# A change to a kernel

A Trainium2 kernel in raw Bass. Each change is traced through the code before it is run; then its result is given, and at the end why.

## The kernel

This version passes the check below. Parts that the changes do not touch are left out, as marked.

~~~python
import concourse.bass as bass
from concourse import mybir
from contextlib import ExitStack
def gnn_two_layer_kernel(nc: bass.Bass, A: dict, out: bass.AP, debug=False):
    F32 = mybir.dt.float32
    I32 = mybir.dt.int32
    BF16 = mybir.dt.bfloat16
    U16 = mybir.dt.uint16
    ALU = mybir.AluOpType
    ACT = mybir.ActivationFunctionType
    X_AXIS = mybir.AxisListType.X
    ds = bass.ds
    P = 128
    N, D = A["x"].shape
    E = A["src"].shape[0]
    H = A["edge_attr_8"].shape[1]
    DH = D // H
    NRBF = A["edge_attr_20"].shape[1]
    C = A["L1_gnn_W_in2f_s"].shape[0]
    FD = A["L0_gnn_W1"].shape[1]
    KT = D // P
    FT = FD // P
    NT = -(-N // P)
    NP = NT * P
    NH = NP // 2
    ROWS = [min(P, N - P * t) for t in range(NT)]
    TILE_PIECES = sum(1 + (r % 16 > 0) for r in ROWS)
    EP = next(p for p in range(P, 0, -1) if E % p == 0)
    EC = E // EP
    EDGE_PIECES = 1 + (EP % 16 > 0)
    TW = (P // 2, P)
    NB = tuple(-(-N // w) for w in TW)
    CHS = tuple((lambda n: n + -n % 4)((E + b * (P - 1)) // P) for b in NB)
    CH0, CH = CHS
    PAIRS = CH0 // 2
    NBM = max(NB)
    W0 = 3 + H
    W1 = 6
    FW = 4 * C
    EG = EC // 4
    JOBS = [(kind, g, 0) for g in range(2) for kind in "TH"]
    for g in range(EG):
        more = g + 2 < EG
        JOBS += [("W", g, 0), ("W", g, 1)] + [("T", g + 2, 0)] * more + [("W", g, 2), ("W", g, 3)] + [("H", g + 2, 0)] * more
    FIRST_GROUPS = 4
    FIRST_JOBS = 4 + 6 * FIRST_GROUPS - 1
    VALUE_JOBS, EARLY_JOBS, LAST_JOBS = FIRST_JOBS + 10, FIRST_JOBS + 12, 6
    WS = 6
    SW = W1 + FW
    SR = 14
    PADS = -(-(CH * P - E) // P)
    WR = 32
    XR = 6
    QB = 10
    MXB = -(-PAIRS // QB)
    QUADS0 = CH0 // 4
    LR = 3
    SU = 2 * NT
    MR = 4
    VR = 22
    PENALTY = 1e30
    EPS = 1e-5
    LOG2 = 0.6931471805599453
    Y0 = (4.0 * 3.141592653589793) ** -0.5
    Y1 = (3.0 / (4.0 * 3.141592653589793)) ** 0.5
    RC = C ** -0.5
    R2F = (2 * C) ** -0.5
    NCOMP = 8
    COMP_SCALE = [Y0 * RC * R2F] + [Y1 * RC * R2F] * 3 + [Y1 * RC * R2F * 3 ** -0.5] + [Y0 * RC * R2F] * 3
    C_OA, C_T, C_OB, C_V = 0, 1, 4, 5
    assert VR % 2 == 0 and CH0 % 8 == 0 and MR <= 4 and CH0 % 4 == 0 and CH % 4 == 0 and EC % 4 == 0 and PAIRS * H <= 512 and D == 4 * C and NCOMP * NT * C > 4096 >= 6 * NT * C
    ctx = ExitStack()
    with ctx:
        def sb(name, shape, dt=F32):
            return ctx.enter_context(nc.sbuf_tensor(name, shape, dt))
        def dram(name, shape, dt=F32):
            return nc.dram_tensor(name, shape, dt, kind="ExternalOutput" if debug else "Internal")
        s_table = dram("s_table", [N * N, H])
        v_table = dram("v_table", [N, D])
        SLOTS_END = (CH0 * P, E + PADS * P)
        slots_dram = [dram(f"slots{k}_dram", [SLOTS_END[k] + P + (P - EP) * EC, (W0, SW)[k]]) for k in range(2)]
        x_table = dram("x_table", [N, D])
        w_table = dram("w_table", [EC, P, FW])
        def region(tensor):
            at = [0]
            def carve(width, dt=F32, parts=P):
                words = width if dt != BF16 else width // 2
                a = tensor[0:parts, at[0]:at[0] + words]
                at[0] += words
                assert at[0] <= tensor.shape[1], (at[0], tensor.shape)
                return a if dt == F32 else a.bitcast(dt)
            return carve
        X = sb("X", [P, NT, D])
        H0 = sb("H0", [P, NT * D])
        HN = sb("HN", [P, NT * D])
        BIG = sb("BIG", [P, KT * NP + 2 * FT * D])
        HT, PART1, PART2 = BIG[:, 0:KT * NP], BIG[:, KT * NP:KT * NP + FT * D], BIG[:, KT * NP + FT * D:]
        ARENA = sb("ARENA", [P, FT * NP])
        WO = sb("WO", [P, KT, D])
# ... lines 100 to 104 left out
        w2 = PART2.rearrange("p (f n) -> p f n", f=FT)
        gelu_t = ARENA[:, :].rearrange("p (f n) -> p f n", f=FT)
        F20_AT = FT * D - EC * NRBF
        heads = sb("heads", [P, EC, W1])
        W1_PIECES, W2_PIECES = FD // D, 6
        carve = region(PART2[:, 0:F20_AT])
# ... lines 111 to 121 left out
        cum = carve(NBM * EC, parts=EP).rearrange("p (t c) -> p t c", c=EC)
        carve = region(PART2[:, 0:F20_AT])
        OTf = carve(PAIRS * P, BF16)
        cm3_all = carve(PAIRS * 6 * H, BF16)
# ... lines 126 to 128 left out
        cm_t = carve(PAIRS * 3 * H, BF16).rearrange("p (c q h) -> p c q h", q=3, h=H)
        carve = region(ARENA)
        qk_t = carve(2 * KT * NP).rearrange("p (b n) -> p b n", b=2 * KT)
        s_buf = [carve(NH * H), carve(NH * H), HN[:, :]]
        v_homes = [ARENA[:, n * D:(n + 1) * D] for n in (0, 1, 2, 3, 4, 5, 6, 7)]
        assert NH * H == NT * D
        v_homes += [ARENA[:, n * D:(n + 1) * D] for n in (8, 17, 18, 19)]
        v_homes += [home[:, n * D:(n + 1) * D] for home in (HT, HN) for n in range(NT)]
        assert len(v_homes) >= VR and NT * D + 6 * D + 2 * H * P + 2 * H * PAIRS <= 17 * D and FT * NP == 20 * D and KT * NP == NT * D
        carve = region(ARENA[:, NT * D + 7 * D:NT * D + 10 * D])
        one_hots = carve(LR * 2 * P, BF16).rearrange("p (w i n) -> p w i n", w=LR, i=2)
        pen = carve(LR * 2 * P, BF16).rearrange("p (w n) -> p w n", w=LR)
        lg3 = carve(LR * 4 * 32, BF16).rearrange("p (w u k) -> p w u k", w=LR, u=4)
        lg_t = carve(LR * P, BF16).rearrange("p (w n) -> p w n", w=LR)
        lg_rest = carve(4 * H).rearrange("p (u h) -> p u h", u=4)
        msgs = ARENA[:, NT * D + 4 * D:NT * D + (4 + MR) * D].rearrange("p (m n) -> p m n", m=MR)
        v_st = PART1[:, KT * 3 * D:].rearrange("p (u n) -> p u n", u=4)
        new_tile = ARENA[:, NT * D + 6 * D + 2 * H * P:][:, 0:2 * H * PAIRS].rearrange("p (w n) -> p w n", w=2)
        assert 2 * H * PAIRS <= 4 * D
        WP = sb("WP", [P, 2 * EP + 3 * FW])
        carve = region(WP)
        f20_t = carve(2 * EP, parts=4 * NRBF).rearrange("p (r n) -> p r n", r=2)
        w_st = [carve(FW) for _ in range(3)] + [w_st2[:, n * FW:(n + 1) * FW] for n in range(3)]
        SMALL = 4 * KT + FT + 2 * KT + 1
        assert len(w_st) == WS
        carve = region(WO[:, :, :].rearrange("p k n -> p (k n)"))
        hid = [carve(4 * EP + P - EP) for _ in range(2)]
        z_both = sb("z_both", [P, 2, 4 * EP])
        za = [carve(4 * EP), z_both[:, 0, :]]
        zr = [carve(4 * EP), z_both[:, 1, :]]
        w_first = [PART1[:, KT * 3 * D + n * FW:KT * 3 * D + (n + 1) * FW] for n in range(4)]
        w_first += [ARENA[:, 2 * KT * NP + n * FW:2 * KT * NP + (n + 1) * FW] for n in range(8)]
        w_first += [w_st[0], w_st[1], w_st[2], ARENA[:, 2 * KT * NP + 8 * FW:2 * KT * NP + 9 * FW]]
        assert len(w_first) == 4 * FIRST_GROUPS and len(w_first) % WS == 4
        xin, xin_t, xst = gelu_t[:, 0:4, :], gelu_t[:, 4:8, :], gelu_t[:, 8:12, :]
        assert C == P
        carve = region(ARENA)
        M = carve(3 * 7 * C).rearrange("p (w m f) -> p w m f", w=3, m=7)
        xg = carve(XR * 4 * C).rearrange("p (w j f) -> p w j f", w=XR, j=4)
        AGG_END = 3 * 7 * C + XR * 4 * C
        agg1 = ARENA[:, 0:NT * NCOMP * C].rearrange("p (t m f) -> p t m f", t=NT, m=NCOMP)
        assert NT * NCOMP * C <= AGG_END
        kept = [PART2[:, n * 2 * C:(n + 1) * 2 * C] for n in range(FT * D // (2 * C))]
        kept += [ARENA[:, AGG_END + n * 2 * C:AGG_END + (n + 1) * 2 * C] for n in range((FT * NP - AGG_END) // (2 * C))]
        carve = region(PART2)
        agg_t = carve(NCOMP * NP).rearrange("p (m n) -> p m n", m=NCOMP)
        carve = region(ARENA[:, AGG_END:])
        s_z = carve(NP)
        s_e = carve(NP)
        s_t = carve(NP)
        v_t = carve(3 * NP).rearrange("p (i n) -> p i n", i=3)
        keyi = sb("keyi", [EP, 2, EC], I32)
        zer = sb("zer", [P, CH0])
        small = sb("small", [P, 2, 4, NBM])
        small_i = sb("small_i", [P, 2, NBM], I32)
        start = sb("start", [P, 2, NBM])
        offs = sb("offs", [P, 2, NBM])
        pos_all = sb("pos", [P, 2, EC], I32)
        pos = pos_all[0:EP, :, :]
# ... lines 188 to 193 left out
        SLOTS = sb("SLOTS", [P, max(CH0 * W0, 2 * SW)])
        slots0 = SLOTS[:, 0:CH0 * W0].rearrange("p (c w) -> p c w", w=W0)
        keys = sb("keys", [P, CH])
        pad_n = sb("pad_n", [P, PADS])
        pad_at = sb("pad_at", [P, 2, PADS])
# ... lines 199 to 210 left out
        apart = sb("apart", [P, 1])
        iota_b = sb("iota_b", [P, P], BF16)
        cols = sb("cols", [P, SMALL])
        lnp = cols[:, 0:4 * KT].rearrange("p (i k) -> p i k", i=4)
        b1col = cols[:, 4 * KT:4 * KT + FT]
        qk_bias = cols[:, 4 * KT + FT:SMALL - 1]
        bf1 = cols[:, SMALL - 1:SMALL]
        MAXIMA = sb("MAXIMA", [P, 2 * SW])
        cmax_all, mc_all = MAXIMA[:, 0:H * PAIRS], MAXIMA[:, SW:SW + H * PAIRS]
        cmax = cmax_all.rearrange("p (h c) -> p h c", h=H)
        mc = mc_all.rearrange("p (h c) -> p h c", h=H)
        assert H * PAIRS <= SW
        kept += [MAXIMA[:, n * 2 * C:(n + 1) * 2 * C] for n in range(2 * SW // (2 * C))]
        def homes(*places):
            return [home[:, n * SW:(n + 1) * SW] for home, count in places for n in range(count)]
        pad_rows = WP[:, 2 * SW:3 * SW]
        stage_kept = homes((SLOTS, 2), (MAXIMA, 2), (WP, 2))
        stage_early = homes((ARENA[:, FT * NP - 8 * SW:], 8))
        stage_late = homes((WO[:, :, :].rearrange("p k n -> p (k n)"), 3), (HN, 4)) + [pad_rows]
        assert len(stage_kept) + len(stage_early) == len(stage_kept) + len(stage_late) == SR and 8 * SW <= 8 * NP
        O = sb("O", [P, 4, P])
        small_rows = O[0:SMALL, 0, :]
        ident_b = sb("ident_b", [P, P], BF16)
        ident = sb("ident", [P, P])
        ones = sb("ones", [P, P])
# ... lines 236 to 250 left out
        w_homes = [home[:, n * SW:(n + 1) * SW] for home in
                   (WO[:, :, :].rearrange("p k n -> p (k n)"), HN, H0, BIG[:, 0:KT * NP + FT * D])
                   for n in range(home.shape[1] // SW)]
        assert len(w_homes) >= WR - 1 and CH % XR == 0
        w_homes += [WP[:, n * SW:(n + 1) * SW] for n in range(3)]
        assert len(w_homes) >= WR and WR % 8 == 0 and CH - WR <= len(kept)
        PS = ctx.enter_context(nc.psum_tensor("PS", [P, 8, 512], F32))
        def pair(b):
            return PS[:, b:b + 2, :].rearrange("p b n -> p (b n)")
        VB = (6, 0, 2)
        def v_bank(t):
            return (0, 2, 4, 1, 3)[t]
        def OB(t):
            return (4, 5, 6, 7, 1)[t]
        def pieces(rows):
            whole = rows - rows % 16
            return [(a, b) for a, b in ((0, whole), (whole, rows)) if a < b]
        sems = {}
        def S(name):
            if name not in sems:
                sems[name] = ctx.enter_context(nc.semaphore(name))
            return sems[name]
        class Chain:
            def __init__(self, eng, name):
                self.eng, self.sem, self.n = eng, S(name), 0
            def __call__(self, ins):
                self.n += 1
                ins.then_inc(self.sem, 1)
                self.eng.wait_ge(self.sem, self.n)
            def mark(self, ins):
                self.n += 1
                ins.then_inc(self.sem, 1)
                return self.n
        class LoopChain:
            def __init__(self, eng, name, per):
                self.eng, self.sem, self.per, self.n, self.base = eng, S(name), per, 0, 0
            def turn(self, i):
                self.i, self.n = i, 0
            def __call__(self, ins):
                self.n += 1
                ins.then_inc(self.sem, 1)
                self.eng.wait_ge(self.sem, self.base + self.i * self.per + self.n)
            def mark(self, ins):
                self.n += 1
                ins.then_inc(self.sem, 1)
                return self.base + self.i * self.per + self.n
        QK_ORDER = [b for j in range(KT) for b in (j, KT + j)]
        QK_BANKS = (4, 6, 2)
        def s_psum(u, j):
            return PS[:, 2 * j:2 * j + 2, 0:NH]
        def s_pair(u, j):
            return s_buf[u % 3].rearrange("p (n h) -> p h n", h=H)[:, 2 * j:2 * j + 2, :]
        def stored_s(u):
            return 16 * sum(1 + (ROWS[w // 2] % 16 > 0) for w in range(u % 3, u + 1, 3))
        def half_col(i, z):
            return half_of[:, i, z:z + 1]
        def mx_rows(b):
            return logit[:, 2 * QB * b:2 * min(QB * (b + 1), PAIRS), :]
        MAX_AT = [1] + [7 + 6 * n for n in range(MXB - 2)]
        def mx_bank(b):
            return 6 + b % 2
        def v_buf(c):
            return v_homes[c % VR]
        def w_job(g, j):
            return 4 * g + j
        def w_stored(b):
            return 16 * len([c for c in range(EC) if c % WS // 2 == b])
        def w_out(c):
            return w_first[c] if c < len(w_first) else w_st[c % WS]
        def first_stored(eng):
            for b in range(WS // 2):
                eng.wait_ge(S(f"st_w{b}"), 16 * len([c for c in range(len(w_first)) if c % WS // 2 == b]))
        def w_buf(c):
            return w_homes[c % WR]
        def w_landed(c):
            return S(f"w_in{c % WR // 8}"), 16 * len([n for n in range(CH) if n // WR <= c // WR and n % WR // 8 == c % WR // 8])
        def w_part(c):
            return w_buf(c)[:, W1:SW]
        def unit(c, i):
            return w_buf(c)[:, 3 + i:4 + i]
        def stage(c):
            n = c % SR
            if n < len(stage_kept):
                return stage_kept[n]
            return (stage_early if c // SR < 2 else stage_late)[n - len(stage_kept)]
        def staged(c):
            return S(f"staged{c % SR // 2}"), 32 * (c // SR + 1)
        def scattered(c):
            return S(f"scattered1_{c % SR // 2}"), 32 * (c // SR + 1)
        def x_landed(c):
            return S(f"x_in{c % XR // 2}"), 32 * (c // XR + 1)
        def vector_kept(c):
            return (kept[c] if c + WR < CH else w_part(c)[:, 0:2 * C]).rearrange("p (i f) -> p i f", i=2)
        def value_jobs(t):
            a, b = [FIRST_JOBS + (VALUE_JOBS - FIRST_JOBS) * (t + n) // NT for n in range(2)]
            return range(a, b)
        def quad_jobs(k, half):
            a, b = [EARLY_JOBS + (2 * k + half + n) * (LAST_AT - EARLY_JOBS) // (2 * QUADS0) for n in range(2)]
            return range(a, b)
        LAST_AT = len(JOBS) - LAST_JOBS
        assert all(kind == "W" for kind, _, _ in JOBS[LAST_AT:])
        def v_landed(c):
            return S(f"v_in{c % VR // 2}"), 32 * (c // VR + 1)
        WO_STEPS = [("att", 0), ("att", 1), ("att", 2), ("norm", 0), ("att", 3), ("norm", 1), ("att", 4),
# ... lines 355 to 358 left out
        def _(sp):
# ... lines 360 to 385 left out
            for k in range(KT):
                sp.dma_start(wqkv[:, k, 2 * D:], wqkv_dram[k, :, 2 * D:]).then_inc(S("ld_wv"), 16)
            sp.dma_start(brow[:, 2 * D:], A["L0_gnn_bqkv"][2 * D:].rearrange("(a n) -> a n", a=1).to_broadcast([P, D])).then_inc(S("ld_brow"), 16)
            def store_filters(jobs):
                for n in jobs:
                    kind, g, j = JOBS[n]
                    if kind != "W":
                        continue
                    c = w_job(g, j)
                    sp.wait_ge(S("job_sb"), n + 1)
                    sp.dma_start(w_table[c, :, :], w_out(c)).then_inc(S(f"st_w{c % WS // 2}"), 16)
# ... lines 397 to 406 left out
            for t in range(NT):
                sp.wait_ge(S("v_rows"), t + 1)
                for a, b in pieces(ROWS[t]):
                    sp.dma_start(v_table[P * t + a:P * t + b, :], v_st[a:b, t % 4, :]).then_inc(S("st_v"), 16)
            sp.dma_start(brow[:, 2 * D:], A["L1_gnn_bf2"][0:FW].rearrange("(a n) -> a n", a=1).to_broadcast([P, FW])).then_inc(S("ld_b2rows"), 16)
            store_filters(range(FIRST_JOBS, EARLY_JOBS))
            sp.wait_ge(S("st_v"), 16 * TILE_PIECES)
# ... lines 414 to 428 left out
            def stage_columns(columns):
                for c in columns:
                    if c >= SR and c % 2 == 0:
                        sp.wait_ge(*scattered(c - SR))
                    if c == 2 * SR + len(stage_kept):
                        sp.wait_ge(S("wo_mm"), NT)
                        sp.wait_ge(S("tr_ps"), len(WO_STEPS))
                        sp.wait_ge(S("padded"), 16 * PADS)
                    sp.dma_start(stage(c)[:, W1:SW], w_table[c, :, :]).then_inc(staged(c)[0], 16)
# ... lines 438 to 451 left out
            for c in range(CH):
                if c == 16:
                    sp.wait_ge(*x_landed(1))
                if c >= WR:
                    sp.wait_ge(S("read_done"), c - WR + 1)
                    sp.wait_ge(S("agg1_mm"), c - WR + 1)
                sp.dma_start(w_buf(c), slots_dram[1][c * P:(c + 1) * P, :]).then_inc(S(f"w_in{c % WR // 8}"), 16)
            sp.dma_start(keys[:, :], slots_dram[1][0:CH * P, 0:1].rearrange("(c p) w -> p (c w)", p=P),
                         allow_slow_non_contiguous=True).then_inc(S("keyed"), 16)
# ... lines 461 to 466 left out
        def _(pool):
# ... lines 468 to 561 left out
            for c in range(CH):
                pool.wait_ge(*w_landed(c))
                if c >= XR:
                    pool.wait_ge(S("read_done"), c - XR + 1)
                pool.indirect_dma_start(
                    out=xg[:, c % XR, :, :].rearrange("p j f -> p (j f)"), out_offset=None, in_=x_table[:, :],
                    in_offset=bass.IndirectOffsetOnAxis(ap=w_buf(c)[:, 1:2].bitcast(I32), axis=0)
                ).then_inc(S(f"x_in{c % XR // 2}"), 16)
        @block.scalar
        def _(act):
# ... lines 572 to 588 left out
            def sqrt_var(k):
                act.wait_ge(S("ln_stats"), k)
                act.wait_ge(S("consts"), 7)
                link(act.activation(std[:, :], mv[:, :, 1], ACT.Ln, bias=eps[:, :]))
                act.activation(rstd[:, :], std[:, :], ACT.Exp, scale=-0.5).then_inc(S("ln_std"), 1)
            def evac_ht(g, first, done, total, scale_bias):
                for k in range(g):
                    act.wait_ge(S(first), k + 1)
                    kw = scale_bias(k)
                    act.activation(ht[:, k, :], pair(2 * (k % 2))[:, 0:NP], ACT.Identity, **kw).then_inc(S(done), 1)
            waiting = []
            def logarithm(g):
                act.wait_ge(S("z_exp"), g + 1)
                act.activation(za[g % 2], za[g % 2], ACT.Ln, bias=1.0).then_inc(S("z_ln"), 1)
            def filter_jobs(jobs):
                for n in jobs:
# ... lines 605 to 608 left out
                    if kind == "T":
                        act.activation(f20_t[:, g % 2, :], bank[0:4 * NRBF, 0:EP], ACT.Copy).then_inc(S("job_sb"), 1)
                    elif kind == "H":
                        if g >= 2:
# ... lines 613 to 615 left out
                        act.wait_ge(link.sem, abs_done)
                        act.activation(za[g % 2], za[g % 2], ACT.Exp, scale=-1.0).then_inc(S("z_exp"), 1)
                        waiting.append(g)
                    else:
# ... lines 620 to 639 left out
            for n, b in enumerate(QK_ORDER):
                act.wait_ge(S("qk_mm"), n + 1)
                act.activation(qk_t[:, b, :].rearrange("p (a n) -> p a n", a=2),
                               PS[:, QK_BANKS[n % 3]:QK_BANKS[n % 3] + 2, 0:NH], ACT.Identity, bias=qk_bias[:, b:b + 1],
                               scale=float(D) ** -0.5 if b < KT else 1.0).then_inc(S("qk_sb"), 1)
            act.wait_ge(S("edge_consts"), 1)
            act.wait_ge(S("head_half"), 1)
# ... lines 647 to 652 left out
            for u in range(SU):
                if u >= 3:
                    act.wait_ge(S(f"st_s{u % 3}"), stored_s(u - 3))
                for j in range(0, KT, 2):
                    act.wait_ge(S("s_mm"), KT * u + j + 1)
                    act.activation(s_pair(u, j), s_psum(u, j), ACT.Copy).then_inc(S("s_sb_a"), 1)
            def quad_out(k):
                w = k % LR
                act.wait_ge(S("lgt_ps"), k + 1)
                act.activation(OTf[:, 2 * k * P:2 * (k + 1) * P], PS[:, 4 + k % 2, 0:2 * P], ACT.Copy)
                if k >= LR:
                    act.wait_ge(S("mask_t"), 2 * (k - LR + 1))
                act.activation(pen[:, w, :], PS[:, 4 + k % 2, 0:2 * P], ACT.Identity, bias=minus_pen[:, :], scale=PENALTY
                               )
                act.activation(lg_t[:, w, :], PS[:, 4 + k % 2, 2 * P:3 * P], ACT.Copy).then_inc(S("lgt_sb"), 1)
            act.preload_act_table_set("natural_log_exp_and_others")
            filter_jobs(range(FIRST_JOBS, EARLY_JOBS))
# ... lines 670 to 679 left out
            act.wait_ge(S("maxima"), 2)
            act.activation(cm3[P // 2:, :, 1], cm_t[P // 2:], ACT.Copy).then_inc(S("cm_sb"), 1)
            for b in range(MXB):
                act.wait_ge(S("shifted"), b + 1)
                act.activation(mx_rows(b), mx_rows(b), ACT.Exp).then_inc(S("exp_done"), 1)
            def sqrt_tile(k, t):
                act.wait_ge(S("tile_stats"), NT * (k - 3) + t + 1)
                act.activation(std[:, t:t + 1], mv[:, t, 1:2], ACT.Sqrt, bias=eps[:, :]).then_inc(S("tile_std"), 1)
            for n, (what, t) in enumerate(WO_STEPS):
# ... lines 689 to 693 left out
                if what == "att":
                    ins = act.activation(dst, block_t, ACT.Copy)
                else:
                    for k in range(KT):
                        ins = act.activation(dst[:, k, :], block_t[:, k, :], ACT.Identity,
                                             scale=lnp[:, 2, k:k + 1], bias=lnp[:, 3, k:k + 1])
                ins.then_inc(S("tr_sb"), 1)
            for f in range(FT):
# ... lines 702 to 708 left out
            def store_rows(t):
                act.wait_ge(S("x_rows"), t + 1)
                for a, b in pieces(ROWS[t]):
                    act.dma_start(x_table[P * t + a:P * t + b, :].rearrange("p (j f) -> p j f", j=4),
                                  xst[a:b, :, t * P:(t + 1) * P]).then_inc(S("st_x"), 16)
            for t in range(NT):
                sqrt_tile(4, t)
                act.wait_ge(S("t4_ps"), t + 1)
                act.activation(xin_t[:, :, t * P:(t + 1) * P], PS[:, t, :].rearrange("p (j n) -> p j n", j=4), ACT.Relu
                               ).then_inc(S("xt_sb"), 1)
                if t:
                    store_rows(t - 1)
            store_rows(NT - 1)
            def dot_first(c):
                act.wait_ge(*x_landed(c))
                if c >= 3:
                    act.wait_ge(S("agg1_mm"), c - 2)
                act.activation(M[:, c % 3, 4, :], xg[:, c % XR, 1, :], ACT.Copy, scale=unit(c, 0)).then_inc(S("dot_a"), 1)
            def key_distance(c):
                act.wait_ge(*w_landed(c))
                return link.mark(act.activation(O[:, c % 4, :], iota_n[:, :], ACT.Abs, bias=w_buf(c)[:, 0:1], scale=-1.0))
            def one_hot(c, distance):
                act.wait_ge(link.sem, distance)
                act.activation(O[:, c % 4, :], O[:, c % 4, :], ACT.Relu, bias=1.0, scale=-1.0).then_inc(S("oh3_act"), 1)
            distance = key_distance(1)
            dot_first(0)
            one_hot(1, distance)
            for c in range(CH):
                if c + 1 < CH:
                    dot_first(c + 1)
                if c % 2 and c + 2 < CH:
                    distance = key_distance(c + 2)
                act.wait_ge(S("t_done"), c + 1)
                for i in range(3):
                    ins = act.activation(M[:, c % 3, 1 + i, :], M[:, c % 3, 6, :], ACT.Copy, scale=unit(c, i))
                ins.then_inc(S("tu_done"), 1)
                if c % 2 and c + 2 < CH:
                    one_hot(c + 2, distance)
            act.wait_ge(S("agg1_closed"), 1)
            for t in range(0, NT, 4):
                n = min(2, NT - t)
                act.activation(agg1[:, t:t + n, C_OB:C_OB + 2, :],
                               PS[:, 5 + t // 2, 0:2 * C * n].rearrange("p (t m f) -> p t m f", t=n, m=2), ACT.Copy
                               ).then_inc(S("agg1_half"), 1)
            for t in range(1, NT, 2):
                act.activation(agg1[:, t, 0:4, :], PS[:, t, :].rearrange("p (m f) -> p m f", m=4), ACT.Copy
                               ).then_inc(S("agg_sb"), 1)
            act.wait_ge(S("agg1_closed"), 2)
            for t in range(0, NT, 4):
                n = min(2, NT - t)
                act.activation(agg1[:, t:t + n, C_V + 1:C_V + 3, :],
                               PS[:, 5 + t // 2, 0:2 * C * n].rearrange("p (t m f) -> p t m f", t=n, m=2), ACT.Copy
                               ).then_inc(S("agg_sb"), 1)
            link(act.activation(std[:, 0:1], eps[:, :], ACT.Exp))
            for m in range(0, NCOMP, 2):
                act.wait_ge(S("t5_ps"), m + 1)
                act.activation(agg_t[:, m, :], pair(2 * (m % 4))[:, 0:NP], ACT.Copy, scale=COMP_SCALE[m]
                               ).then_inc(S("at_sb_a"), 1)
            act.wait_ge(S("sz_mm"), 1)
            act.activation(s_z.rearrange("p (a n) -> p a n", a=2), PS[:, 4:6, 0:NH], ACT.Copy).then_inc(S("sz"), 1)
            act.wait_ge(S("s_abs"), 1)
            link(act.activation(s_t[:, :], s_e[:, :], ACT.Exp))
            act.activation(s_e[:, :], s_t[:, :], ACT.Ln, bias=1.0).then_inc(S("sz"), 1)
        @block.vector
        def _(dve):
# ... lines 774 to 835 left out
            def chunk_tiles(k):
                chunk = iota_c if k else iota_m
                link(dve.tensor_scalar(tilef[:, k, :], chunk[:, :], start[:, k, 1:2], None, ALU.is_ge))
                for t in range(2, NB[k]):
                    link(dve.scalar_tensor_tensor(out=tilef[:, k, :], in0=chunk[:, :], scalar=start[:, k, t:t + 1],
                                                  in1=tilef[:, k, :], op0=ALU.is_ge, op1=ALU.add))
                if k == 0:
                    link(dve.tensor_copy(out=tilei[:, 0, :], in_=tilef[:, 0, :]))
                    link(dve.tensor_scalar(tilei[:, 0, :], tilei[:, 0, :], 1, None, ALU.arith_shift_right))
                    dve.tensor_copy(out=tile_p[:, :], in_=tilei[:, 0, :]).then_inc(S("tiles"), 1)
                else:
                    dve.tensor_copy(out=tilei[:, k, :], in_=tilef[:, k, :]).then_inc(S("tiles"), 1)
# ... lines 848 to 852 left out
            H_AT = [n for n, (kind, _, _) in enumerate(JOBS) if kind == "H"]
            def hidden(g):
                dve.wait_ge(S("z_ln"), g + 1)
                dve.scalar_tensor_tensor(out=hid[g % 2][:, 0:4 * EP], in0=za[g % 2], scalar=-LOG2, in1=zr[g % 2], op0=ALU.add, op1=ALU.add
                                         ).then_inc(S("h_sb"), 1)
            def hidden_of(jobs):
                for g in range(FIRST_GROUPS + 1, EG):
                    if min(H_AT[g] + 4, LAST_AT - 1) in jobs:
                        hidden(g)
            def row_stats(src):
                for t in range(NT):
                    link(dve.bn_stats(stats[:, t, :], src[:, t, :]))
                    ins = dve.bn_aggr(mv[:, t, :], stats[:, t, :])
                    if t < NT - 1:
                        link(ins)
                    if (src is X, t) in ((True, 1), (False, 3)):
                        hidden(0 if src is X else 3)
                ins.then_inc(S("ln_stats"), 1)
                hidden(1 if src is X else 4)
# ... lines 872 to 919 left out
            def slot_data():
                dve.wait_ge(S("ld_slots0"), 16)
                link(dve.tensor_copy(out=gidx[:, 2, :], in_=slots0[:, :, :].bitcast(I32)[:, :, 2]))
                dve.sem_inc(S("slots_ready"), 1)
                link(dve.scalar_tensor_tensor(out=local_w[:, :], in0=tilef[:, 0, :], scalar=float(-TW[0]),
                                              in1=slots0[:, :, 0], op0=ALU.mult, op1=ALU.add))
                link(dve.scalar_tensor_tensor(out=local[:, :], in0=tile_p[:, :], scalar=float(-P), in1=slots0[:, :, 0],
                                              op0=ALU.mult, op1=ALU.add))
                link(dve.tensor_copy(out=gidx[:, 0, :], in_=slots0[:, :, :].bitcast(I32)[:, :, 1]))
                dve.sem_inc(S("slots_ready"), 1)
# ... lines 930 to 959 left out
            def tile_edges(z):
                if z == 0:
                    link(dve.memset(new_tile, 1.0))
                rows = slice(z * P // 2, (z + 1) * P // 2)
                first = tilef[rows, 0, z:CH0:2]
                for w in range(2):
                    link(dve.tensor_tensor(out=edge[rows, w, :, 1 - w:PAIRS - w],
                                           in0=first[:, 1:PAIRS].unsqueeze(1).to_broadcast([P // 2, H, PAIRS - 1]),
                                           in1=first[:, 0:PAIRS - 1].unsqueeze(1).to_broadcast([P // 2, H, PAIRS - 1]),
                                           op=ALU.not_equal))
            def scale_edges():
                dve.tensor_scalar(new_tile, new_tile, -PENALTY, None, ALU.mult)
                link(dve.tensor_tensor(out=apart[:, :], in0=tilef[:, 0, CH0 - 2:CH0 - 1], in1=tilef[:, 0, CH0 - 1:CH0],
                                       op=ALU.not_equal))
                link(dve.tensor_scalar(apart[:, :], apart[:, :], -PENALTY, None, ALU.mult))
            def onehots(k):
                w = k % LR
                if k >= LR:
                    dve.wait_ge(S("lgt_ps"), k - LR + 1)
                for u in range(4):
                    c = 4 * k + u
                    ins = dve.tensor_scalar(one_hots[:, w, u // 2, u % 2 * P // 2:(u % 2 + 1) * P // 2], iota_b[:, 0:P // 2],
                                            local_w[:, c:c + 1], None, ALU.is_equal)
                ins.then_inc(S("oh_done"), 1)
# ... lines 984 to 996 left out
            def chunk_max(c):
                dve.wait_ge(S("mask_t"), c + 1)
                dve.tensor_reduce(out=cmax[:, :, c], in_=pair(2 * (c % 2)).rearrange("p (h n) -> p h n", h=H),
                                  axis=X_AXIS, op=ALU.max).then_inc(S("max_done"), 1)
# ... lines 1001 to 1037 left out
            def shift_logits(b):
                width = min(QB, PAIRS - QB * b)
                dve.wait_ge(S("mx_mm"), QB * b + width)
                mx = PS[:, mx_bank(b), 0:width * 6 * H].rearrange("p (e q h) -> p q e h", q=3, h=H)
                for part in range(2):
                    link(dve.tensor_tensor(out=mx_rows(b), in0=mx_rows(b), in1=mx[:, part], op=ALU.subtract))
                dve.tensor_tensor(out=mx_rows(b), in0=mx_rows(b), in1=mx[:, 2], op=ALU.subtract).then_inc(S("shifted"), 1)
            shift_logits(0)
            def add_bias(columns):
                for c in columns:
                    dve.wait_ge(*staged(c))
                    dve.tensor_copy(out=stage(c)[:, 0:W1].bitcast(U16), in_=heads[:, c, :].bitcast(U16))
                    rows_c = stage(c)[0:EP, W1:SW]
                    dve.scalar_tensor_tensor(out=rows_c, in0=brow[0:EP, 2 * D:], scalar=rcut[0:EP, c:c + 1], in1=rows_c,
                                             op0=ALU.mult, op1=ALU.add).then_inc(S("biased"), 1)
# ... lines 1053 to 1076 left out
            for t in range(NT):
                dve.tensor_tensor(out=hn[:, t, :].rearrange("p (h d) -> p h d", h=H),
                                  in0=PS[:, t, :].rearrange("p (h d) -> p h d", h=H),
                                  in1=den[:, 0, t * H:(t + 1) * H].unsqueeze(2).to_broadcast([P, H, DH]),
                                  op=ALU.mult).then_inc(S("att_sb"), 1)
            def tile_stats(k, src, t):
                link(dve.bn_stats(stats[:, t, :], src))
                dve.bn_aggr(mv[:, t, :], stats[:, t, :]).then_inc(S("tile_stats"), 1)
            def tile_rstd(k, t):
                dve.wait_ge(S("tile_std"), NT * (k - 3) + t + 1)
                link(dve.reciprocal(rstd[:, t:t + 1], std[:, t:t + 1]))
# ... lines 1088 to 1102 left out
            def tile_out(t):
                dve.wait_ge(S("w2_mm"), t + 1)
                link(dve.tensor_tensor(out=X[:, t, :], in0=PS[:, t, :], in1=X[:, t, :], op=ALU.add))
                tile_stats(4, X[:, t, :], t)
            def tile_input(t):
                at = slice(t * P, (t + 1) * P)
                tile_rstd(4, t)
                for dst, src in ((xin[:, 0, at], X[:, t, 0:C]),
                                 (xin[:, 1:4, at], X[:, t, C:D].rearrange("p (c i) -> p i c", i=3))):
                    ins = dve.tensor_scalar(dst, src, mv[:, t, 0:1], rstd[:, t:t + 1], ALU.subtract, ALU.mult)
                ins.then_inc(S("hn4"), 1)
            def tile_projected(t):
                dve.wait_ge(S("xin_mm"), t + 1)
                dve.tensor_copy(out=xst[:, :, t * P:(t + 1) * P], in_=PS[:, t, :].rearrange("p (j n) -> p j n", j=4)
                                ).then_inc(S("x_rows"), 1)
# ... lines 1118 to 1121 left out
                if t:
                    tile_projected(t - 1)
                add_bias(range(min(EC - 14 + 5 * t, EC), min(EC - 9 + 5 * t, EC)))
            tile_projected(NT - 1)
            def one_hot(c, key):
                dve.tensor_scalar(O[:, c % 4, :], iota_n[:, :], key, None, ALU.is_equal).then_inc(S("oh3_done"), 1)
            def filters(c):
                return w_part(c).rearrange("p (b f a) -> p a b f", b=2, a=2)
            def keep_vectors(c):
                dve.wait_ge(S("m_done"), c + 1)
                dve.tensor_tensor(out=vector_kept(c), in0=xg[:, c % XR, 2:4, :],
                                  in1=filters(c)[:, 1, 1:2, :].to_broadcast([P, 2, C]), op=ALU.mult).then_inc(S("read_done"), 1)
            for c in range(CH):
                W = filters(c)
                x = xg[:, c % XR, :, :]
                m = M[:, c % 3, :, :]
                u = [unit(c, i) for i in range(3)]
                dve.wait_ge(*x_landed(c))
                if c >= 3:
                    dve.wait_ge(S("agg1_mm"), c - 2)
                dve.tensor_tensor(out=m[:, 0:7:6, :], in0=W[:, 0, :, :], in1=x[:, 0:1, :].to_broadcast([P, 2, C]), op=ALU.mult
                                  ).then_inc(S("t_done"), 1)
                dve.wait_ge(S("dot_a"), c + 1)
                dve.scalar_tensor_tensor(out=m[:, 4, :], in0=x[:, 2, :], scalar=u[1], in1=m[:, 4, :],
                                         op0=ALU.mult, op1=ALU.add).then_inc(S("dot"), 1)
                if c:
                    keep_vectors(c - 1)
                dve.wait_ge(S("dot"), 2 * c + 1)
                dve.scalar_tensor_tensor(out=x[:, 0, :], in0=x[:, 3, :], scalar=u[2], in1=m[:, 4, :],
                                         op0=ALU.mult, op1=ALU.add).then_inc(S("dot"), 1)
                if c % 2 == 0:
                    one_hot(c, w_buf(c)[:, 0:1])
                dve.wait_ge(S("dot"), 2 * c + 2)
                dve.tensor_tensor(out=m[:, 4:6, :], in0=W[:, 1, :, :], in1=x[:, 0:2, :], op=ALU.mult).then_inc(S("m_done"), 1)
            keep_vectors(CH - 1)
            dve.wait_ge(S("agg1_closed"), 1)
            dve.tensor_copy(out=agg1[:, 2:4, C_OB:C_OB + 2, :], in_=PS[:, 6, :].rearrange("p (t m f) -> p t m f", t=2, m=2)
                            ).then_inc(S("agg1_half"), 1)
            dve.wait_ge(S("keyed"), 16)
            for c in range(4):
                one_hot(c, keys[:, c:c + 1])
            for t in range(0, NT, 2):
                dve.tensor_copy(out=agg1[:, t, 0:4, :], in_=PS[:, t, :].rearrange("p (m f) -> p m f", m=4)
                                ).then_inc(S("agg_sb"), 1)
            for c in range(4, CH):
                dve.wait_ge(S("agg2_mm"), c - 3)
                one_hot(c, keys[:, c:c + 1])
            dve.wait_ge(S("agg1_closed"), 2)
            dve.tensor_copy(out=agg1[:, 2:4, C_V + 1:C_V + 3, :], in_=PS[:, 6, :].rearrange("p (t m f) -> p t m f", t=2, m=2)
                            ).then_inc(S("agg_sb"), 1)
            for m in range(1, NCOMP, 2):
                dve.wait_ge(S("t5_ps"), m + 1)
                dve.tensor_scalar(agg_t[:, m, :], pair(2 * (m % 4))[:, 0:NP], COMP_SCALE[m], None, ALU.mult
# ... lines 1175 to 1194 left out
        def _(pe):
            pe.wait_ge(S("consts"), 7)
            def bucket_sums(k):
                pe.wait_ge(S("counts"), k + 1)
                nb = NB[k]
                pe.matmul(PS[:, 0, 0:nb], tri[0:EP, :], cum[:, 0:nb, EC - 1], start=True, stop=True)
                pe.matmul(PS[:, 0, nb:2 * nb], ones[0:EP, :], cum[:, 0:nb, EC - 1], start=True, stop=True
                          ).then_inc(S("prefix"), 1)
# ... lines 1203 to 1219 left out
            def filter_jobs(jobs):
                for n in jobs:
                    job_out(n)
# ... lines 1223 to 1226 left out
            def transposes(groups, ready, done, freed, src, banks):
                pe.wait_ge(S(ready), NT)
                for k in range(groups):
                    if k >= 2:
                        pe.wait_ge(S(freed), k - 1)
                    for t in range(NT):
                        ins = pe.transpose(pair(banks[k % 2])[:, t * P:(t + 1) * P], src(k, t), ident[:, :])
                    ins.then_inc(S(done), 1)
# ... lines 1235 to 1270 left out
            def transpose_quad(k):
                w = k % LR
                pe.wait_ge(S("oh_done"), k + 1)
                if k >= 2:
                    pe.wait_ge(S("lgt_sb"), k - 1)
                for i in range(2):
                    ins = pe.matmul(PS[:, 4 + k % 2, i * P:(i + 1) * P], one_hots[:, w, i, :], ident_b[:, :], start=True, stop=True)
                pe.wait_ge(S("split"), k + 1)
                pe.matmul(PS[:, 4 + k % 2, 2 * P:3 * P], lg3[:, w, :, :].rearrange("p u k -> p (u k)"), ident_b[:, :], start=True, stop=True
                          ).then_inc(S("lgt_ps"), 1)
            def spread(p, i, w):
                rows = slice(0, P)
                if p >= 2:
                    pe.wait_ge(S("max_done"), p - 1)
                for b in range(2):
                    pe.matmul(PS[:, 2 * (p % 2) + b, :], ident_b[:, :],
                              pen[:, w, i * P:(i + 1) * P].unsqueeze(1).to_broadcast([P, H // 2, P]), start=True, stop=False)
                    for h in range(H // 2):
                        ins = pe.matmul(PS[:, 2 * (p % 2) + b, h * P:(h + 1) * P], pick[rows, i, b * H // 2 + h, :],
                                        lg_t[rows, w, :], start=False, stop=(h == H // 2 - 1))
                ins.then_inc(S("mask_t"), 1)
            turn_tiles = []
            def load_tiles(c, n, key):
                _, tiles = nc.values_load_multi_w_load_instructions(
                    tilei[0:1, key, ds(c, n)], engines=(mybir.EngineType.PE,), min_val=0, max_val=NT - 1,
                    skip_runtime_bounds_check_because="a count of at most NT - 1 comparisons that hold")
                turn_tiles[:] = tiles
                return tiles
# ... lines 1299 to 1314 left out
            def open_close(banks, start):
                for b in banks:
                    ins = pe.matmul(PS[:, b, :], zeros_l, zeros_r, start=start, stop=not start)
                return ins
# ... lines 1319 to 1328 left out
            def maxima_to_edges(b):
                if b >= 2:
                    pe.wait_ge(S("shifted"), b - 1)
                for p in range(QB * b, min(QB * (b + 1), PAIRS)):
                    at = slice(p % QB * 6 * H, (p % QB + 1) * 6 * H)
                    pe.matmul(PS[:, mx_bank(b), at], OTf[:, p * P:(p + 1) * P], cm3[:, p].rearrange("p z q h -> p (z q h)"),
                              start=True, stop=True).then_inc(S("mx_mm"), 1)
# ... lines 1336 to 1351 left out
            def output_projection(t):
                pe.wait_ge(S("tr_sb"), WO_STEPS.index(("att", t)) + 1)
                for k in range(KT):
                    ins = pe.matmul(PS[:, t, :], ht[:, k, t * P:(t + 1) * P], WO[:, k, :],
                                    start=(k == 0), stop=(k == KT - 1))
                ins.then_inc(S("wo_mm"), 1)
# ... lines 1358 to 1383 left out
            def transpose_input(t):
                pe.wait_ge(S("hn4"), t + 1)
                for j in range(4):
                    ins = pe.transpose(PS[:, t, j * P:(j + 1) * P], xin[:, j, t * P:(t + 1) * P], ident[:, :])
                ins.then_inc(S("t4_ps"), 1)
            def project_input(t):
                pe.wait_ge(S("xt_sb"), t + 1)
                for j in range(4):
                    ins = pe.matmul(PS[:, t, j * C:(j + 1) * C], xin_t[:, j, t * P:(t + 1) * P],
                                    win[:, min(j, 1), :], start=True, stop=True)
                ins.then_inc(S("xin_mm"), 1)
            for t in range(NT):
                for f in range(FT):
                    ins = pe.matmul(PS[:, t, :], gelu_t[:, f, t * P:(t + 1) * P], w2[:, f, :],
                                    start=(f == 0), stop=(f == FT - 1))
                    if f == FT - 1:
                        ins.then_inc(S("w2_mm"), 1)
                    if f == 7 and t >= 1:
                        transpose_input(t - 1)
                    if f == 11 and t >= 1:
                        project_input(t - 1)
            transpose_input(NT - 1)
# ... lines 1406 to 1408 left out
            pe.wait_ge(S("tiles"), 2)
            open_close(range(NT), True)
            def scatter_bank(tile):
                return PS[:, ds(tile, 1), :].rearrange("p a n -> p (a n)")
            def scatter_half(tile):
                return PS[:, 5:8, :].rearrange("p b n -> p (b n)")[:, ds(tile * (2 * C), 2 * C)]
            for c in range(CH):
                if c % 4 == 0:
                    load_tiles(c, 4, 1)
                tile = turn_tiles[c % 4]
                pe.wait_ge(S("tu_done"), c + 1)
                pe.wait_ge(S("oh3_act" if c % 2 else "oh3_done"), c // 2 + 1)
                pe.matmul(scatter_bank(tile), O[:, c % 4, :], M[:, c % 3, 0:4, :].rearrange("p m f -> p (m f)"),
                          start=False, stop=False)
                pe.wait_ge(S("m_done"), c + 1)
                pe.matmul(scatter_half(tile), O[:, c % 4, :], M[:, c % 3, 4:6, :].rearrange("p m f -> p (m f)"),
                          start=False, stop=False).then_inc(S("agg1_mm"), 1)
            open_close(range(8), False).then_inc(S("agg1_closed"), 1)
            pe.wait_ge(S("agg1_half"), 3)
            open_close(range(5, 8), True)
            for c in range(CH):
                if c % 4 == 0:
                    load_tiles(c, 4, 1)
                tile = turn_tiles[c % 4]
                pe.wait_ge(S("oh3_done"), CH // 2 + c + 1)
                pe.matmul(scatter_half(tile), O[:, c % 4, :], vector_kept(c).rearrange("p i f -> p (i f)"),
                          start=False, stop=False).then_inc(S("agg2_mm"), 1)
            open_close(range(5, 8), False).then_inc(S("agg1_closed"), 1)
            pe.wait_ge(S("agg_sb"), NT + 3)
            for m in range(NCOMP):
                if m >= 4:
                    pe.wait_ge(S("at_sb") if m % 2 else S("at_sb_a"), m // 2 - 1)
                for t in range(NT):
                    ins = pe.transpose(pair(2 * (m % 4))[:, t * P:(t + 1) * P], agg1[:, t, m, :], ident[:, :])
                ins.then_inc(S("t5_ps"), 1)
            pe.wait_ge(S("at_sb"), NCOMP // 2)
            pe.wait_ge(S("at_sb_a"), NCOMP // 2)
            for a in range(2):
                for k in range(2):
# ... lines 1448 to 1464 left out
_OUTS = [((625, 512), "float32")]
def kernel(**inputs):
# ... lines 1467 to 1472 left out
    for name in inputs:
        a = _np.ascontiguousarray(inputs[name])
        arrays[f"in_{name}_dram"] = a
        args[name] = nc.dram_tensor(f"in_{name}_dram", a.shape, _mybir.dt.from_np(a.dtype), kind="ExternalInput").ap()
    out = nc.dram_tensor("out_0_dram", _OUTS[0][0], _mybir.dt.from_np(_np.dtype(_OUTS[0][1])), kind="ExternalOutput").ap()
# ... lines 1478 to 1481 left out
~~~

## The check

Each version is built for the chip and then run in the instruction-level simulator with its race detector on. The run must end, and the outputs must be finite and agree with the reference within bounds. A version can fail by a data race, a semaphore race, a deadlock, NaN or inf, wrong values, a read of memory that it has not written, or a refusal by the build. The simulator fills memory that was never written with NaN and refuses most reads of bytes that still belong to an earlier tile.

## Change 1, to the kernel above

~~~diff
--- before.py
+++ after.py
@@ -51,6 +51,7 @@
     PADS = -(-(CH * P - E) // P)
     WR = 32
     XR = 6
+    MB = 4
     QB = 10
     MXB = -(-PAIRS // QB)
     QUADS0 = CH0 // 4
@@ -163,16 +164,16 @@
         xin, xin_t, xst = gelu_t[:, 0:4, :], gelu_t[:, 4:8, :], gelu_t[:, 8:12, :]
         assert C == P
         carve = region(ARENA)
-        M = carve(3 * 7 * C).rearrange("p (w m f) -> p w m f", w=3, m=7)
+        M = carve(MB * 7 * C).rearrange("p (w m f) -> p w m f", w=MB, m=7)
         xg = carve(XR * 4 * C).rearrange("p (w j f) -> p w j f", w=XR, j=4)
-        AGG_END = 3 * 7 * C + XR * 4 * C
+        AGG_END = MB * 7 * C + XR * 4 * C
         agg1 = ARENA[:, 0:NT * NCOMP * C].rearrange("p (t m f) -> p t m f", t=NT, m=NCOMP)
         assert NT * NCOMP * C <= AGG_END
         kept = [PART2[:, n * 2 * C:(n + 1) * 2 * C] for n in range(FT * D // (2 * C))]
         kept += [ARENA[:, AGG_END + n * 2 * C:AGG_END + (n + 1) * 2 * C] for n in range((FT * NP - AGG_END) // (2 * C))]
         carve = region(PART2)
         agg_t = carve(NCOMP * NP).rearrange("p (m n) -> p m n", m=NCOMP)
-        carve = region(ARENA[:, AGG_END:])
+        carve = region(ARENA[:, NT * NCOMP * C:])
         s_z = carve(NP)
         s_e = carve(NP)
         s_t = carve(NP)
@@ -220,6 +221,7 @@
         cmax = cmax_all.rearrange("p (h c) -> p h c", h=H)
         mc = mc_all.rearrange("p (h c) -> p h c", h=H)
         assert H * PAIRS <= SW
+        kept += [z_both.rearrange("p a n -> p (a n)")[:, n * 2 * C:(n + 1) * 2 * C] for n in range(8 * EP // (2 * C))]
         kept += [MAXIMA[:, n * 2 * C:(n + 1) * 2 * C] for n in range(2 * SW // (2 * C))]
         def homes(*places):
             return [home[:, n * SW:(n + 1) * SW] for home, count in places for n in range(count)]
@@ -721,9 +723,9 @@
             store_rows(NT - 1)
             def dot_first(c):
                 act.wait_ge(*x_landed(c))
-                if c >= 3:
-                    act.wait_ge(S("agg1_mm"), c - 2)
-                act.activation(M[:, c % 3, 4, :], xg[:, c % XR, 1, :], ACT.Copy, scale=unit(c, 0)).then_inc(S("dot_a"), 1)
+                if c >= MB:
+                    act.wait_ge(S("agg1_mm"), c - MB + 1)
+                act.activation(M[:, c % MB, 4, :], xg[:, c % XR, 1, :], ACT.Copy, scale=unit(c, 0)).then_inc(S("dot_a"), 1)
             def key_distance(c):
                 act.wait_ge(*w_landed(c))
                 return link.mark(act.activation(O[:, c % 4, :], iota_n[:, :], ACT.Abs, bias=w_buf(c)[:, 0:1], scale=-1.0))
@@ -733,15 +735,18 @@
             distance = key_distance(1)
             dot_first(0)
             one_hot(1, distance)
+            dot_first(1)
             for c in range(CH):
-                if c + 1 < CH:
-                    dot_first(c + 1)
-                if c % 2 and c + 2 < CH:
-                    distance = key_distance(c + 2)
                 act.wait_ge(S("t_done"), c + 1)
                 for i in range(3):
-                    ins = act.activation(M[:, c % 3, 1 + i, :], M[:, c % 3, 6, :], ACT.Copy, scale=unit(c, i))
+                    ins = act.activation(M[:, c % MB, 1 + i, :], M[:, c % MB, 6, :], ACT.Copy, scale=unit(c, i))
                 ins.then_inc(S("tu_done"), 1)
+                if c % 2 and c + 2 < CH:
+                    if c >= 2:
+                        act.wait_ge(S("agg1_mm"), c - 1)
+                    distance = key_distance(c + 2)
+                if c + 2 < CH:
+                    dot_first(c + 2)
                 if c % 2 and c + 2 < CH:
                     one_hot(c + 2, distance)
             act.wait_ge(S("agg1_closed"), 1)
@@ -1131,28 +1136,40 @@
                 dve.wait_ge(S("m_done"), c + 1)
                 dve.tensor_tensor(out=vector_kept(c), in0=xg[:, c % XR, 2:4, :],
                                   in1=filters(c)[:, 1, 1:2, :].to_broadcast([P, 2, C]), op=ALU.mult).then_inc(S("read_done"), 1)
+            def second_product(c):
+                x = xg[:, c % XR, :, :]
+                dve.wait_ge(*x_landed(c))
+                dve.wait_ge(S("dot_a"), c + 1)
+                dve.scalar_tensor_tensor(out=M[:, c % MB, 4, :], in0=x[:, 2, :], scalar=unit(c, 1), in1=M[:, c % MB, 4, :],
+                                         op0=ALU.mult, op1=ALU.add).then_inc(S("dot"), 1)
+            def scalar_messages(c):
+                if c >= MB:
+                    dve.wait_ge(S("agg1_mm"), c - MB + 1)
+                dve.tensor_tensor(out=M[:, c % MB, 0:7:6, :], in0=filters(c)[:, 0, :, :],
+                                  in1=xg[:, c % XR, 0:1, :].to_broadcast([P, 2, C]), op=ALU.mult).then_inc(S("t_done"), 1)
+            dve.wait_ge(*w_landed(0))
+            one_hot(0, w_buf(0)[:, 0:1])
+            second_product(0)
+            scalar_messages(0)
             for c in range(CH):
-                W = filters(c)
                 x = xg[:, c % XR, :, :]
-                m = M[:, c % 3, :, :]
-                u = [unit(c, i) for i in range(3)]
-                dve.wait_ge(*x_landed(c))
-                if c >= 3:
-                    dve.wait_ge(S("agg1_mm"), c - 2)
-                dve.tensor_tensor(out=m[:, 0:7:6, :], in0=W[:, 0, :, :], in1=x[:, 0:1, :].to_broadcast([P, 2, C]), op=ALU.mult
-                                  ).then_inc(S("t_done"), 1)
-                dve.wait_ge(S("dot_a"), c + 1)
-                dve.scalar_tensor_tensor(out=m[:, 4, :], in0=x[:, 2, :], scalar=u[1], in1=m[:, 4, :],
+                m = M[:, c % MB, :, :]
+                dve.wait_ge(S("t_done"), c + 1)
+                dve.scalar_tensor_tensor(out=x[:, 0, :], in0=x[:, 3, :], scalar=unit(c, 2), in1=m[:, 4, :],
                                          op0=ALU.mult, op1=ALU.add).then_inc(S("dot"), 1)
-                if c:
-                    keep_vectors(c - 1)
-                dve.wait_ge(S("dot"), 2 * c + 1)
-                dve.scalar_tensor_tensor(out=x[:, 0, :], in0=x[:, 3, :], scalar=u[2], in1=m[:, 4, :],
-                                         op0=ALU.mult, op1=ALU.add).then_inc(S("dot"), 1)
-                if c % 2 == 0:
-                    one_hot(c, w_buf(c)[:, 0:1])
+                if c + 1 < CH:
+                    second_product(c + 1)
                 dve.wait_ge(S("dot"), 2 * c + 2)
-                dve.tensor_tensor(out=m[:, 4:6, :], in0=W[:, 1, :, :], in1=x[:, 0:2, :], op=ALU.mult).then_inc(S("m_done"), 1)
+                dve.tensor_tensor(out=m[:, 4:6, :], in0=filters(c)[:, 1, :, :], in1=x[:, 0:2, :], op=ALU.mult).then_inc(S("m_done"), 1)
+                if c + 1 < CH:
+                    scalar_messages(c + 1)
+                if c % 2 == 0 and c + 2 < CH:
+                    dve.wait_ge(*w_landed(c + 2))
+                    if c >= 2:
+                        dve.wait_ge(S("agg1_mm"), c - 1)
+                    one_hot(c + 2, w_buf(c + 2)[:, 0:1])
+                if c < CH - 1:
+                    keep_vectors(c)
             keep_vectors(CH - 1)
             dve.wait_ge(S("agg1_closed"), 1)
             dve.tensor_copy(out=agg1[:, 2:4, C_OB:C_OB + 2, :], in_=PS[:, 6, :].rearrange("p (t m f) -> p t m f", t=2, m=2)
@@ -1418,10 +1435,10 @@
                 tile = turn_tiles[c % 4]
                 pe.wait_ge(S("tu_done"), c + 1)
                 pe.wait_ge(S("oh3_act" if c % 2 else "oh3_done"), c // 2 + 1)
-                pe.matmul(scatter_bank(tile), O[:, c % 4, :], M[:, c % 3, 0:4, :].rearrange("p m f -> p (m f)"),
+                pe.matmul(scatter_bank(tile), O[:, c % 4, :], M[:, c % MB, 0:4, :].rearrange("p m f -> p (m f)"),
                           start=False, stop=False)
                 pe.wait_ge(S("m_done"), c + 1)
-                pe.matmul(scatter_half(tile), O[:, c % 4, :], M[:, c % 3, 4:6, :].rearrange("p m f -> p (m f)"),
+                pe.matmul(scatter_half(tile), O[:, c % 4, :], M[:, c % MB, 4:6, :].rearrange("p m f -> p (m f)"),
                           start=False, stop=False).then_inc(S("agg1_mm"), 1)
             open_close(range(8), False).then_inc(S("agg1_closed"), 1)
             pe.wait_ge(S("agg1_half"), 3)
~~~

### Trace

**1. The diff in order.**
- `MB = 4` is added. M gets four windows, and `AGG_END` moves.
- The final `s_z`, `s_e`, `s_t`, `v_t` carve starts at `NT * NCOMP * C`.
- `kept` gains pieces of `z_both` ahead of the MAXIMA pieces.
- ACT: `dot_first` uses MB, runs two columns ahead, and sits after the three copies. `key_distance` gets its own `agg1_mm` wait.
- DVE: `second_product` and `scalar_messages` run one column ahead, even one-hots run two ahead, and `keep_vectors(c)` closes turn c. Semaphores: dot, t_done, m_done, read_done, oh3_done.
- PE: the M index becomes `c % MB`.

**2. Sizes.** N=625 and D=512 give NT=5, NP=640, C=128. `FT * NP == 20 * D` gives ARENA 10240 words and FT=16. M takes 4·896=3584 words and xg 3072, so AGG_END=6656. agg1 needs 5120, so the assert holds. The final carve is 6·640=3840 words. From 6656 it would end at 10496, but from 5120 it ends at 8960 and fits.

**3. Is `CH - WR <= len(kept)` still true?** E is not printed. The old list held 32+17+4=53 pieces. The new one holds 32+14+4=50 plus `8*EP // 256`. With E=10000, EP=125, EC=80 and CH=10635//128=83, rounded to 84. That gives 3 more pieces: 53 against 52 needed. Also 84 % 6 = 0. This E fits the printed asserts but is inferred. The three pieces end at word 768 of 1000, in bounds. `z_both.rearrange` is called on the tensor itself rather than on a slice; the Bass notes list `rearrange` on a tensor, so nothing supports a refusal.

**4. Who still uses `z_both` when kept[46..48] are written?** It is `za[1]` and `zr[1]`. `hidden` reads both after `z_ln`, on DVE, the engine that later writes kept. The filter tables built from them are stored, staged and scattered before `w_landed`. Parts of `filter_jobs` are left out; the printed accesses are all finished.

**5. ARENA overlays at the start.** M covers 0..3583, over xin and xin_t. xg covers 3584..6655, reaching into xst (5120..7679). M's first write is `dot_first(0)` after `x_landed(0)`. A gather reads `x_table`, which needs the stores of xst and the projections behind them; the Pool wait itself is left out. The new xg range needs no different ordering from the old one, whose slots also reached past 5120. The kept tail up to 10239 lies on gelu data that PE read before the last projection.

**6. ARENA overlays at the end.** agg1 covers 0..5119, hence M and xg slots 0, 1, 2. Those slots last hold columns 78, 79, 80. Their keep_vectors precede `m_done` of column 83 on DVE, and PE waits for that before `agg1_closed`. `keep_vectors(83)` reads slot 5, at 6144..6655, outside agg1. s_z at 5120 is written after `sz_mm`, behind all agg2 matmuls, so xg and the kept pieces are dead. No overlap remains live.

**7. DVE counts, first trips.** Before the loop: one_hot(0) gives oh3_done 1, second_product(0) gives dot 1, scalar_messages(0) gives t_done 1. Turn 0: wait t_done ≥ 1, third product gives dot 2, second_product(1) gives dot 3, wait dot ≥ 2, m_done 1, scalar_messages(1) gives t_done 2, one_hot(2), keep_vectors(0).
Turn 1: wait t_done ≥ 2, dot 4, second_product(2) gives dot 5, wait dot ≥ 4.

**8. Does the third product see finished `m[:, 4, :]`?** The old wait on `2 * c + 1` is gone. The Trainium skill warns that back-to-back DVE operations are unsafe without a semaphore. Here `dve.wait_ge(S("t_done"), c + 1)` waits for scalar_messages(c), issued after second_product(c) on the strict-FIFO DVE. Its completion covers the earlier one, closing the read.

**9. Can dot ≥ 2c+2 be met by second_product(c+1)?** That increment is number 2c+3, after the third product on the same engine, so reaching 2c+2 needs the third product. On turn 83 there is no look-ahead and the count is exactly 168. x[:,0] is overwritten only after t_done shows scalar_messages(c) has read it.

**10. M reuse.** For c=4 both ACT and DVE wait agg1_mm ≥ 1, column 0's second matmul, which follows the first in PE order. For c=40 they wait 37, column 36; for c=83, 80, column 79. The ACT copies into planes 1..3 follow t_done, which follows the same wait. second_product follows dot_a, which follows it too.

**11. O reuse.** ACT turn 1 writes O[3], its first use in this loop. Turn 3 writes O[1] for column 5 after agg1_mm ≥ 2, which covers column 1. DVE turn 2 writes O[0] for column 4 after agg1_mm ≥ 1, column 0. The last even turn that builds one, 80, writes column 82 after agg1_mm ≥ 79, column 78. oh3_done ends at 42, so `CH // 2 + c + 1` still matches the second pass; oh3_act also ends at 42. one_hot(0) precedes x_landed but has `w_landed(0)` directly above it.

**12. Kept writes inside w_buf for c ≥ 52.** They cover words 0..255 of the filter part, b=0. The keep reads b=1. scalar_messages(c) and the m[:,4:6] product read b=0 earlier, and m_done is waited first.

**13. Deadlock?** DVE turn c needs dot_a c+2, issued in ACT turn c-1. That turn needs t_done c, from DVE turn c-2, and agg1_mm ≥ c-2, column c-3. DVE's own one_hot(c+2) needs column c-2, whose m_done is already issued and whose copies belong to ACT turn c-2. An even `x_landed(c+2)` on ACT also needs gather c+3, hence read_done c-2, column c-3. For turn 10 that is column 7, already kept without needing ACT turn 10. w_landed(c+2) needs at most load c+9, hence read_done and agg1_mm at c-22. All edges point backwards.

**14. Buffer release.** read_done(c) now comes in turn c, but after second_product(c+1) and its x_landed and dot_a waits. Column c's third product and m[:,4:6] are behind m_done c+1. SP additionally waits agg1_mm, which covers ACT's unit reads through tu_done. xg slot reuse is likewise safe: ACT's read of x[:,1] ended before dot_a. A pair's 32 increments are full before the next round can start.

**15. Weighing.** No certain fault emerges. The riskiest new access is the third product's read of `m[:, 4, :]`, closed by the t_done wait. Leftover risk lies in the z_both view, the inferred E and the omitted lines. The forecast is a pass.

Verdict before the run: it passes the check (chance of passing: 83 in 100).

### Result

The version passed the check. It also gave the right result on a Trainium2 chip.

## Why change 1 passed

A near version failed with a data race:

~~~text
RaceCondition: Single-core race (core 0)
WRITE(O) without proper synchronization with prior op READ(O) which is PE instruction #1426, but this WRITE is only synchronized with PE instructions through #1416.
Prior Instruction I-10263 :  PE Matmult out=[dt.float32@PS_set:R[PE_tmp_10261][[4096, 128], [1, 256]]] in=[dt.float32@ARENA_set+512:[[10240, 128], [1, 256]], dt.float32@O_set:[[512, 128], [1, 128]]] start_tensor_calc=False stop_tensor_calc=False tile_size=(128, 128) tile_position=(0, 0)  update:S[agg1_mm]++1
[cut]
~~~

From that version to this one:

~~~diff
--- before.py
+++ after.py
@@ -743,4 +743,6 @@
                 ins.then_inc(S("tu_done"), 1)
                 if c % 2 and c + 2 < CH:
+                    if c >= 2:
+                        act.wait_ge(S("agg1_mm"), c - 1)
                     distance = key_distance(c + 2)
                 if c + 2 < CH:
@@ -1164,4 +1166,6 @@
                 if c % 2 == 0 and c + 2 < CH:
                     dve.wait_ge(*w_landed(c + 2))
+                    if c >= 2:
+                        dve.wait_ge(S("agg1_mm"), c - 1)
                     one_hot(c + 2, w_buf(c + 2)[:, 0:1])
                 if c < CH - 1:
~~~

The easiest break is reuse of the four O windows once key rows are built two columns ahead. Column c+2 takes the window of column c-2, so its write needs `agg1_mm` at c-1.

In the turn order, the last PE wait before `one_hot(c + 2, ...)` on DVE is in `scalar_messages(c + 1)`: `agg1_mm` at c-2, which covers only column c-3. On ACT, `dot_first(c+1)` gave the same c-2 before `key_distance(c + 2)`. Both are one column short. The added `wait_ge(S("agg1_mm"), c - 1)` closes each.

The near version lacks both lines. Its message names a matmul reading `O_set` at offset 0 and ARENA+512, with a 256-wide output and `agg1_mm` update: the `scatter_half` matmul of a column divisible by 4. The writer is cut; ACT writes only O[1] and O[3] in this loop, so it is likely the DVE `one_hot(c + 2, ...)`. The ACT race is not run separately.

The passing kernel was protected otherwise: DVE wrote column c after `agg1_mm` at c-2, where c-3 suffices, and ACT's `dot_first(c + 1)` waited for c-1. The rule, from the code and the message: a window that another engine reads may be overwritten only after the writing engine has waited for a count that covers its last reader.

The trace in hindsight. The forecast was right. Step 11 decided it: column 4 after `agg1_mm` 1, column 5 after 2, column 82 after 79. It did not note that without those waits the remaining ones are one column short, and step 15 ranked the `m[:, 4, :]` read as riskier.

Step 5 is false in one place: "The kept tail up to 10239 lies on gelu data". Words 6656 to 7679 last held xst, which ACT's DMA stores read; only 7680 to 10239 last held gelu data.

Step 3 guessed E=10000; steps 4 and 5 rested partly on left-out lines. The pass settles the doubts about the `z_both` view and whether kept is long enough.

To carry over. When a producer is moved to run further ahead over a rotating buffer, recompute for each moved write the reader count that frees its window, and check that a wait before that write reaches it; a neighbouring buffer's wait may stop one column short.
